# A change to a kernel

A Trainium2 kernel in raw Bass. Each change is traced through the code before it is run; then its result is given, and at the end why.

## The inputs

From the reference program:

~~~python
kernel_name = 'mk_metaformer_d1_conv_nchw128_r2_2fcd9e'
~~~

The reference program's inputs, by name, type and shape:

~~~text
x: float32 [4, 64, 32, 32]
L0_conv_offset_w: float32 [18, 64, 3, 3]
L0_conv_offset_b: float32 [18]
L0_conv_mask_w: float32 [9, 64, 3, 3]
L0_conv_mask_b: float32 [9]
L0_conv_weight: float32 [64, 64, 3, 3]
L0_conv_bn_gamma: float32 [64]
L0_conv_bn_beta: float32 [64]
L0_conv_bn_mean: float32 [64]
L0_conv_bn_var: float32 [64]
L0_ffn_sigma: float32 [16]
L0_ffn_phi: float32 [2048, 16]
L0_ffn_M_u: float32 [4, 3, 64, 64]
L0_ffn_M_phi_plus: float32 [4, 16, 64, 64]
L0_ffn_M_phi_minus: float32 [4, 16, 64, 64]
L0_ffn_log_weights: float32 [4]
L0_ffn_gumbel: float32 [4]
~~~

## The kernel

This version passes the check below. Parts that the changes do not touch are left out, as marked.

~~~python
import numpy as np
import concourse.bass as bass
from concourse import mybir
from contextlib import ExitStack
F32, F16, I32 = mybir.dt.float32, mybir.dt.float16, mybir.dt.int32
ALU, ACT, AX = mybir.AluOpType, mybir.ActivationFunctionType, mybir.AxisListType
P = 128
B, C, H, W = 4, 64, 32, 32
T = H * W
BP = B // 2
NJ = T // (2 * P)
NQ = BP * NJ
NR = 2 * NQ
BLK = 4
TAPS = 9
NOFF = 3 * TAPS
NCH = 32
ROW = 4 * C
SIDE = H + 1
PH, PW = H + 2, W + 2
K = 16
HALF = T // 2
BRANCHES = 4
HLEN = HALF + 2
HPAD = P + 2
HROW = HPAD + HALF + 2
START = 2
LN1_EPS, LN2_EPS, BN_EPS = 1e-6, 1e-5, 1e-5
U_SCALE = 32.0
PHI_SCALE = 256.0
NSLOT = 4
SEGS = [(0, HALF // 8), (HALF // 8, HALF // 4), (HALF // 4, HALF // 2), (HALF // 2, HALF)]
RSQRT_SEED = float(0x5F3759DF)
TAP_HALVES = (range(0, 5), range(5, 9))
NCOL = P + 1
WARM_UP = 6
PASSES = [(n, tuple(range(n % NJ + 1))) for n in range(NQ - 1)] + [(NQ - 1, tuple(range(NJ - 1))), (NQ - 1, (NJ - 1,))]
def metaformer_kernel(nc, x, offset_w, offset_b, mask_w, mask_b, weight, gamma, beta, mean, var,
                      sigma, phi, m_u, m_plus, m_minus, log_weights, gumbel, ident_in, grid_in, first_row_in, out):
    ctx = ExitStack()
    with ctx:
        def sb(name, shape, dt=F32):
            return ctx.enter_context(nc.sbuf_tensor(name, shape, dt))
        def sem(name):
            return ctx.enter_context(nc.semaphore(name))
        def dram(name, shape, dt=F32):
            return nc.dram_tensor(name, shape, dt, kind="Internal").ap()
        def ap(a, offset, dims):
            return bass.AP(a.tensor, offset, dims)
        padded = dram("padded", [B, PH, PW, C])
        table = [dram(f"corner_table{i}", [2 * SIDE * SIDE, ROW]) for i in range(BP)]
# ... lines 52 to 54 left out
        ident, swap = ident_swap[:, 0, :], ident_swap[:, 1, :]
# ... lines 56 to 59 left out
        ones = sb("ones", [K, P])
# ... lines 61 to 64 left out
        w_raw = sb("w_raw", [C, C * TAPS])
        w_scaled = sb("w_scaled", [C, TAPS * C])
        w_main = sb("w_main", [P, 5, C])
        bn_col = sb("bn_col", [C, 2])
        bn_row = sb("bn_row", [P, 4, C])
        x_both = sb("x_both", [P, 2 * BP * T])
        x_ch = x_both[:, 0:BP * T].rearrange("c (b t) -> c b t", b=BP)
# ... lines 72 to 88 left out
        G = sb("G", [P, BLK, TAPS, ROW])
        V = sb("V", [P, 2, TAPS * C])
# ... lines 91 to 96 left out
        st2 = sb("st2", [P, 6, 2])
# ... lines 98 to 102 left out
        phi_sb = sb("phi_sb", [P, NJ, 2, K])
        f_max = sb("f_max", [K, 4])
        f_rows = sb("f_rows", [K, 2, 2, HROW], F16)
        f_diag = sb("f_diag", [K, K])
        sig = sb("sig", [P, 4, K])
        f_scale = sb("f_scale", [P, K])
# ... lines 109 to 119 left out
        bank = [ctx.enter_context(nc.psum_tensor(f"bank{i}", [P, 512], F32)) for i in range(8)]
        conv_ps, acc_ps = bank[0:2], bank[2:4]
        val_ps, tail_ps, off_ps = bank[4:6], bank[6], bank[7]
        y_ps = tail_ps[:, 256:256 + 2 * C]
        s_x = [sem(f"s_x{i}") for i in range(BP)]
        s_ident, s_const, s_woff, s_w, s_bn, s_phi, s_mats, s_small = (
            sem(n) for n in ("s_ident", "s_const", "s_woff", "s_w", "s_bn", "s_phi", "s_mats", "s_small"))
# ... lines 127 to 131 left out
        woff_ready, woff_turned, woff_copied = sem("woff_ready"), sem("woff_turned"), sem("woff_copied")
        w_ready, w_turned, w_copied = sem("w_ready"), sem("w_turned"), sem("w_copied")
        phi_turned, f_rows_ready, f_rows_stored = sem("phi_turned"), sem("f_rows_ready"), sem("f_rows_stored")
        diag_ready, f_scale_ready, f_scale_done = sem("diag_ready"), sem("f_scale_ready"), sem("f_scale_done")
# ... lines 136 to 154 left out
        N_SMALL = 3
        block = ctx.enter_context(nc.Block())
        @block.sync
        def _(sp):
            sp.dma_start(ident_swap[:], ident_in).then_inc(s_ident, 16)
            for bp in range(BP):
                sp.dma_start(x_ch[:, bp, :], ap(x, bp * 2 * C * T, [[T, P], [1, T]])).then_inc(s_x[bp], 16)
            sp.dma_start(w_off_raw[0:2 * TAPS, :], ap(offset_w, 0, [[C * TAPS, 2 * TAPS], [1, C * TAPS]])).then_inc(s_woff, 16)
            sp.dma_start(w_off_raw[2 * TAPS:NOFF, :], ap(mask_w, 0, [[C * TAPS, TAPS], [1, C * TAPS]])).then_inc(s_woff, 16)
# ... lines 164 to 166 left out
            sp.dma_start(off_bias[:, 2 * TAPS:NOFF], ap(mask_b, 0, [[0, P], [1, TAPS]])).then_inc(s_const, 16)
            sp.dma_start(sig[:, 0, :], ap(sigma, 0, [[0, P], [1, K]])).then_inc(s_small, 16)
            sp.dma_start(br[:, 0, :], ap(log_weights, 0, [[0, P], [1, BRANCHES]])).then_inc(s_small, 16)
            sp.dma_start(br[:, 1, :], ap(gumbel, 0, [[0, P], [1, BRANCHES]])).then_inc(s_small, 16)
# ... lines 171 to 176 left out
            for col in (0, PW - 1):
                sp.dma_start(ap(padded, edge + col * C, [[PH * edge, B], [edge, H], [1, C]]),
                             zeros[:, 0:C]).then_inc(border_stored, 16)
            sp.dma_start(phi_sb[:], ap(phi, 0, [[2 * K, P], [2 * P * K, NJ], [1, 2 * K]])).then_inc(s_phi, 16)
            sp.wait_ge(border_stored, 16 * (2 * B + 2))
            def store_table(bp):
                sp.wait_ge(n_ready, bp + 1)
                for j in range(NJ):
                    for b2 in range(2):
                        b = 2 * bp + b2
                        dst = ap(padded, ((b * PH + 1 + H - 8 * (j + 1)) * PW + 1) * C, [[edge, 8], [2 * C, 16], [1, 2 * C]])
                        sp.dma_start(dst, n_store[:, 4 * bp + j, b2, :, :]).then_inc(padded_stored[bp], 16)
                sp.wait_ge(padded_stored[bp], 16 * 2 * NJ)
                for b2 in range(2):
                    for cy in range(2):
# ... lines 192 to 194 left out
            def load_matrices():
                for i, m in enumerate((m_plus, m_minus)):
                    for kh in range(2):
                        for r in range(BRANCHES):
                            sp.dma_start(m_raw[C * kh:C * kh + C, r, i, :, :],
                                          ap(m, (r * K + 8 * kh) * C * C, [[C, C], [C * C, 8], [1, C]])).then_inc(s_mats, 16)
                for half in range(2):
                    for r in range(BRANCHES):
                        sp.dma_start(mu_raw[C * half:C * half + C, r, :],
                                      ap(m_u, r * 3 * C * C, [[C, C], [C * C, 3], [1, C]])).then_inc(s_mats, 16)
# ... lines 205 to 218 left out
            for m, (n, j2s) in enumerate(PASSES):
                ncol = 2 + P * (n % NJ - j2s[0] + 1)
                seg0, nseg = unit_ranges(n % NJ)
                with sp.Fori(0, 2) as i:
                    for kk in range(8):
                        slot = kk % NSLOT
                        sp.wait_ge(filt_used[slot], START + 4 * m + 2 * i + kk // NSLOT)
                        k = 8 * i + kk
                        sp.dma_start(ring_h[:, slot].rearrange("s p h c -> s (p h) c")[:, :, 0:ncol],
                                     ap(hankel, k * 4 * HROW + HPAD - 2 - (P - 1), [[1, P], [HROW, 4], [1, ncol]])
                                     ).then_inc(filt_loaded[slot], 16)
                        sp.dma_start(ring_m[:, slot, 0:(3 * nseg - 1) * C],
                                     ap(mix_d, k * C * 12 * C + seg0 * 3 * C, [[C, 2], [12 * C, C], [1, (3 * nseg - 1) * C]])
                                     ).then_inc(filt_loaded[slot], 16)
        @block.gpsimd
        def _(pool):
            pool.memset(zeros[:], 0.0).then_inc(zeroed, 1)
            pool.memset(n_pad[:], 0.0)
            pool.memset(w_off[:], 0.0).then_inc(zeroed, 1)
            pool.memset(uT[:, :, :, 0:1], 0.0).then_inc(zeroed, 1)
            for bp in range(BP):
                pool.wait_ge(table_stored[bp], 16 * 4)
                with pool.Fori(0, NJ // 2) as i:
                    for h in range(2):
                        q = 4 * bp + 2 * i + h
                        pool.wait_ge(idx_ready, q + 1)
                        for k in range(BLK):
                            pool.wait_ge(v_ready[k % 2], START + 2 * q + k // 2 - 1)
                            pool.sem_inc(pool_marks, 1)
                            for tap in range(TAPS):
                                pool.indirect_dma_start(
                                    G[:, k, tap, :], None, table[bp],
                                    bass.IndirectOffsetOnAxis(ap=idx[:, h, k, tap:tap + 1], axis=0)
                                ).then_inc(gathered[k], 16)
        @block.vector
        def _(dve):
            steps = [0]
            def chain(ins):
                steps[0] += 1
                ins.then_inc(dve_step, 1)
                dve.wait_ge(dve_step, steps[0])
            def rsqrt(y, v, t):
                link(dve.tensor_scalar(t.bitcast(I32), v.bitcast(I32), 1, None, ALU.logical_shift_right))
                link(dve.tensor_scalar(y.bitcast(I32), t.bitcast(I32), -1.0, RSQRT_SEED, ALU.mult, ALU.add))
                for _ in range(3):
                    link(dve.scalar_tensor_tensor(t, y, -0.5, y, ALU.mult, ALU.mult))
                    link(dve.tensor_tensor(t, t, v, ALU.mult))
                    link(dve.scalar_tensor_tensor(y, t, 1.5, y, ALU.add, ALU.mult))
# ... lines 267 to 272 left out
            for bp in range(BP):
                dve.wait_ge(s_x[bp], 16)
                dve.tensor_copy(x_rev[:, bp, :], x_ch[:, bp, ::-1]).then_inc(x_reversed, 1)
            dve.wait_ge(s_woff, 32)
            raw = w_off_raw[:].rearrange("o (c t) -> o t c", t=TAPS)
# ... lines 278 to 281 left out
            for bp in range(BP):
# ... lines 283 to 297 left out
                last.then_inc(n_ready, 1)
            def offsets(bp):
                dve.wait_ge(off_turned, bp + 1)
                for b2 in range(2):
                    dst = offs[:, 4 * bp:4 * bp + 4, b2::2, :].rearrange("s (g j) p n -> s g (j p) n", g=2)
                    src = off_ps[:, 256 * b2:256 * b2 + 256].rearrange("s (m g n) -> s g m n", m=4, g=2)
                    last = dve.tensor_tensor(dst, grid[:].rearrange("s (g m) n -> s g m n", g=2), src[:, :, :, 0:NOFF], ALU.subtract)
                last.then_inc(off_copied, 1)
            def masks(bp):
                m = mask[:, 4 * bp:4 * bp + 4].rearrange("s q k t -> s (q k t)")
                dve.wait_ge(mask_exp, bp + 1)
                link(dve.tensor_scalar(m, m, 1.0, None, ALU.add))
                link(dve.reciprocal(m, m))
            def positions(q, slot):
                o = offs[:, q] if isinstance(q, int) else offs[:, bass.ds(q, 1)].rearrange("s o k n -> s (o k) n")
                mk = mask[:, q] if isinstance(q, int) else mask[:, bass.ds(q, 1)].rearrange("s o k n -> s (o k) n")
                pk = pos[:].rearrange("s k t a -> s k (t a)")
                link(dve.tensor_scalar(pk, o[:, :, 0:2 * TAPS], 0.0, float(H + 1), ALU.max, ALU.min))
                link(dve.tensor_copy(pos_i[:], pos[:]))
                link(dve.tensor_tensor(corner[:], pos_i[:], pos[:], ALU.is_gt))
                link(dve.tensor_tensor(corner[:], pos_i[:], corner[:], ALU.subtract))
                link(dve.tensor_scalar(corner[:], corner[:], float(H), None, ALU.min))
                dve.tensor_tensor(frac[:], pos[:], corner[:], ALU.subtract)
                link(dve.scalar_tensor_tensor(idx_f[:], corner[:, :, :, 0], float(SIDE), corner[:, :, :, 1], ALU.mult, ALU.add))
                dve.tensor_tensor(idx[:, slot], idx_f[:], first_row[:].unsqueeze(2).broadcast_to([P, BLK, TAPS]), ALU.add
                                  ).then_inc(idx_ready, 1)
                link(dve.tensor_scalar(anti[:], frac[:], -1.0, 1.0, ALU.mult, ALU.add))
                dve.tensor_tensor(my[:, 0], mk, anti[:, :, :, 0], ALU.mult)
                link(dve.tensor_tensor(my[:, 1], mk, frac[:, :, :, 0], ALU.mult))
                for cy in range(2):
                    dve.tensor_tensor(wts[:, slot, :, :, 2 * cy], my[:, cy], anti[:, :, :, 1], ALU.mult)
                    last = dve.tensor_tensor(wts[:, slot, :, :, 2 * cy + 1], my[:, cy], frac[:, :, :, 1], ALU.mult)
                link(last)
            dve.wait_ge(s_small, 16 * N_SMALL)
            link(dve.tensor_tensor(br[:, 2, :], br[:, 0, :], br[:, 1, :], ALU.add))
            link(dve.tensor_reduce(br[:, 3, 0:1], br[:, 2, :], AX.X, ALU.max))
            dve.tensor_scalar(br[:, 4, :], br[:, 2, :], br[:, 3, 0:1], None, ALU.subtract).then_inc(br_ready, 1)
            for r in range(BRANCHES):
                dve.memset(br[:, 8, r:r + 1], float(BRANCHES - r))
            rsqrt(sig[:, 1, :], sig[:, 0, :], sig[:, 2, :])
            link(dve.tensor_tensor(sig[:, 1, :], sig[:, 1, :], sig[:, 0, :], ALU.mult))
            offsets(0)
            masks(0)
            positions(0, 0)
            dve.wait_ge(s_w, 16)
            dve.wait_ge(s_bn, 16 * 6)
            bn = bn_row[C:C + 1]
            tmp = expo[C:C + 1]
            link(dve.tensor_scalar(bn_col[:, 1:2], bn_col[:, 1:2], BN_EPS, None, ALU.add))
            rsqrt(st2[0:C, 0, 0:1], bn_col[:, 1:2], st2[0:C, 1, 0:1])
            link(dve.tensor_tensor(bn_col[:, 0:1], bn_col[:, 0:1], st2[0:C, 0, 0:1], ALU.mult))
            dve.tensor_scalar(w_scaled[:].rearrange("o (t c) -> o t c", t=TAPS),
                              w_raw[:].rearrange("o (c t) -> o t c", t=TAPS), bn_col[:, 0:1], None, ALU.mult
                              ).then_inc(w_ready, 1)
            link(dve.tensor_scalar(bn[:, 3, :], bn[:, 3, :], BN_EPS, None, ALU.add))
            rsqrt(tmp[:, 0, :], bn[:, 3, :], tmp[:, 1, :])
            link(dve.tensor_tensor(bn[:, 0, :], bn[:, 0, :], tmp[:, 0, :], ALU.mult))
            link(dve.tensor_tensor(bn[:, 2, :], bn[:, 2, :], bn[:, 0, :], ALU.mult))
            dve.tensor_tensor(w_main[C:C + 1, 4, :], bn[:, 1, :], bn[:, 2, :], ALU.subtract).then_inc(w_ready, 1)
            dve.wait_ge(br_exp, 1)
            link(dve.reciprocal(br[:, 3, 2:3], br[:, 3, 1:2]))
            link(dve.tensor_scalar(br[:, 6, :], br[:, 5, :], br[:, 3, 2:3], None, ALU.mult))
            link(dve.tensor_reduce(br[:, 3, 3:4], br[:, 6, :], AX.X, ALU.max))
            link(dve.scalar_tensor_tensor(br[:, 7, :], br[:, 6, :], br[:, 3, 3:4], br[:, 8, :], ALU.is_ge, ALU.mult))
            link(dve.tensor_reduce(br[:, 3, 0:1], br[:, 7, :], AX.X, ALU.max))
            link(dve.tensor_scalar(br[:, 7, :], br[:, 7, :], br[:, 3, 0:1], None, ALU.is_equal))
            link(dve.tensor_tensor(br[:, 7, :], br[:, 7, :], br[:, 6, :], ALU.subtract))
            link(dve.tensor_tensor(br[:, 9, :], br[:, 7, :], br[:, 6, :], ALU.add))
            for r in range(BRANCHES):
                for sign in range(2):
                    last = dve.tensor_scalar(w_diag[:, r, sign, :], ident, br[:, 9, r:r + 1], 1.0 - 2.0 * sign, ALU.mult, ALU.mult)
            last.then_inc(w_diag_ready, 1)
            dve.wait_ge(phi_turned, 1)
            for par in range(2):
                last = dve.tensor_reduce(f_max[:, 2 + par:3 + par], bank[par][0:K, :], AX.X, ALU.max, apply_absolute_value=True)
            link(last)
            link(dve.tensor_tensor(f_max[:, 0:1], f_max[:, 2:3], f_max[:, 3:4], ALU.max))
            link(dve.tensor_scalar(f_max[:, 0:1], f_max[:, 0:1], 1e-30, 1.0 / PHI_SCALE, ALU.max, ALU.mult))
            link(dve.reciprocal(f_max[:, 1:2], f_max[:, 0:1]))
            for par in range(2):
                row = f_rows[:, par, :, HPAD:HPAD + HALF]
                link(dve.tensor_scalar(row[:, 0, :], bank[par][0:K, :], f_max[:, 1:2], None, ALU.mult))
                last = dve.scalar_tensor_tensor(row[:, 1, :], bank[par][0:K, :], f_max[:, 1:2], row[:, 0, :], ALU.mult, ALU.subtract)
            last.then_inc(f_rows_ready, 1)
            link(dve.reciprocal(f_max[:, 2:3], f_max[:, 1:2]))
            dve.tensor_scalar(f_diag[:], ident[0:K, 0:K], f_max[:, 2:3], None, ALU.mult).then_inc(diag_ready, 1)
            rsqrt(sig[:, 3, :], sig[:, 1, :], sig[:, 2, :])
            link(dve.tensor_tensor(sig[:, 3, :], sig[:, 3, :], sig[:, 1, :], ALU.mult))
            dve.wait_ge(f_scale_ready, 1)
            dve.scalar_tensor_tensor(f_scale[:], bank[4][:, 0:K], 1.0 / U_SCALE, sig[:, 3, :], ALU.mult, ALU.mult
                                     ).then_inc(f_scale_done, 1)
            def weigh(q, slot, p, b2):
                k = 2 * p + b2
                dve.wait_ge(gathered[k], 16 * TAPS * (q + 1))
                g = G[:, k].rearrange("s t (n c) -> s (t n) c", c=C)
                w = wts[:, slot, k].rearrange("s t n -> s (t n)").unsqueeze(2).broadcast_to([P, 4 * TAPS, C])
                link(dve.tensor_tensor(g, g, w, ALU.mult))
                link(dve.tensor_tensor(G[:, k, :, 0:2 * C], G[:, k, :, 0:2 * C], G[:, k, :, 2 * C:4 * C], ALU.add))
                if b2 == 0:
                    dve.wait_ge(val_turned, START + 2 * q + p)
                dve.tensor_tensor(V[:, b2].rearrange("s (t c) -> s t c", c=C), G[:, k, :, 0:C], G[:, k, :, C:2 * C], ALU.add
                                  ).then_inc(v_ready[b2], 1)
            def finish(q, p):
                r = 2 * q + p
                xs = x_tok[:, bass.ds(q, 1), p].rearrange("s o b c -> s (o b) c")
                x2 = x2_tok[:, bass.ds(r, 1)].rearrange("s o b c -> s (o b) c")
                hi = u_hi[:, bass.ds(q, 1), :, p].rearrange("s o b c -> s (o b) c")
                lo = u_lo[:, bass.ds(q, 1), :, p].rearrange("s o b c -> s (o b) c")
                u = u_tok[:].rearrange("s (b c) -> s b c", b=2)
                dve.wait_ge(y_exp, r + 1)
                link(dve.tensor_scalar(expo[:], expo[:], 1.0, None, ALU.add))
                link(dve.reciprocal(sil[:], expo[:]))
                dve.tensor_tensor(sil[:], y_ps.rearrange("s (b c) -> s b c", b=2), sil[:], ALU.mult).then_inc(y_used, 1)
                dve.wait_ge(y_used, START + r + 1)
                link(dve.tensor_tensor(x2, xs, sil[:], ALU.add))
                dve.sem_inc(dve_marks, 1)
                link(dve.tensor_reduce(st2[:, 0, :], x2, AX.X, ALU.add))
                link(dve.tensor_scalar(st2[:, 1, :], st2[:, 0, :], 1.0 / C, None, ALU.mult))
                link(dve.tensor_tensor(cen[:], x2, st2[:, 1, :].unsqueeze(2).broadcast_to([P, 2, C]), ALU.subtract))
                link(dve.tensor_tensor(sq[:], cen[:], cen[:], ALU.mult))
                link(dve.tensor_reduce(st2[:, 2, :], sq[:], AX.X, ALU.add))
                link(dve.tensor_scalar(st2[:, 3, :], st2[:, 2, :], 1.0 / C, LN2_EPS, ALU.mult, ALU.add))
                rsqrt(st2[:, 4, :], st2[:, 3, :], st2[:, 5, :])
                dve.wait_ge(u_turned, START + r)
                link(dve.tensor_tensor(u, cen[:],
                                       st2[:, 4, :].unsqueeze(2).broadcast_to([P, 2, C]), ALU.mult))
                link(dve.tensor_scalar(hi, u, U_SCALE, None, ALU.mult))
                dve.scalar_tensor_tensor(lo, u, U_SCALE, hi, ALU.mult, ALU.subtract).then_inc(u_ready, 1)
            def quarter(q, slot, last=False):
                if not last:
                    positions(q + 1, 1 - slot)
                weigh(q, slot, 1, 0)
                finish(q, 0)
                weigh(q, slot, 1, 1)
                if not last:
                    weigh(q + 1, 1 - slot, 0, 0)
                finish(q, 1)
                if not last:
                    weigh(q + 1, 1 - slot, 0, 1)
            offsets(1)
            masks(1)
            weigh(0, 0, 0, 0)
            weigh(0, 0, 0, 1)
            quarter(0, 0)
            per_loop = LINKS_PER_QUARTER * 2
            with dve.Fori(0, NQ // 2 - 1) as i:
                at0 = steps[0]
                def link(ins, i=i, at0=at0):
                    steps[0] += 1
                    ins.then_inc(dve_step, 1)
                    dve.wait_ge(dve_step, steps[0] + per_loop * i)
                quarter(2 * i + 1, 1)
                quarter(2 * i + 2, 0)
                assert steps[0] - at0 == per_loop, (steps[0] - at0)
            steps[0] += per_loop * (NQ // 2 - 2)
            link = chain
            quarter(NQ - 1, 1, last=True)
        @block.scalar
        def _(act):
            act.dma_start(w_raw[:], ap(weight, 0, [[C * TAPS, C], [1, C * TAPS]])).then_inc(s_w, 16)
            for i, v in enumerate((gamma, var)):
                act.dma_start(bn_col[:, i:i + 1], ap(v, 0, [[1, C], [1, 1]])).then_inc(s_bn, 16)
            for i, v in enumerate((gamma, beta, mean, var)):
                act.dma_start(bn_row[C:C + 1, i, :], ap(v, 0, [[C, 1], [1, C]])).then_inc(s_bn, 16)
            for s in (u_copied, *conv_copied):
                act.sem_inc(s, START)
            for g in range(4):
                bp, jj = divmod(g, 2)
                act.wait_ge(x_turned, g + 1)
                act.copy(x_tok[:, 4 * bp + 2 * jj:4 * bp + 2 * jj + 2].rearrange("s q p b c -> s (q p b c)"),
                         bank[g][:]).then_inc(x_copied, 1)
            act.wait_ge(woff_turned, 1)
            act.wait_ge(zeroed, 2)
            act.copy(w_off[:, :, 0:NOFF], bank[6][:, 0:TAPS * NOFF].rearrange("c (t n) -> c t n", t=TAPS)).then_inc(woff_copied, 1)
            def lay_out_normalised(bp):
                for jj in range(2):
                    act.wait_ge(n_turned, 2 * bp + jj + 1)
                    for p in range(2):
                        last = act.copy(n_pad[:, bp, 17 - 16 * jj:33 - 16 * jj, 2 - p:2 - p + W - 1:2],
                                        bank[2 + jj][:, 256 * p:256 * p + 256].rearrange("c (y x) -> c y x", x=16))
                    last.then_inc(n_copied, 1)
            def lay_out_offsets(bp):
                act.wait_ge(off_done, bp + 1)
                if bp:
                    act.wait_ge(off_turned, bp)
                act.copy(off_ch[:, 0, :], bank[0][:])
                act.copy(off_ch[:, 1, :], bank[1][:]).then_inc(off_laid, 1)
            def exp_masks(bp):
                act.wait_ge(off_copied, bp + 1)
                qs = slice(4 * bp, 4 * bp + 4)
                act.activation(mask[:, qs].rearrange("s q k t -> s (q k) t"),
                               offs[:, qs].rearrange("s q k n -> s (q k) n")[:, :, 2 * TAPS:NOFF], ACT.Exp).then_inc(mask_exp, 1)
            lay_out_normalised(0)
            act.wait_ge(br_ready, 1)
            act.activation(br[:, 5, :], br[:, 4, :], ACT.Exp, accum_out=br[:, 3, 1:2]).then_inc(br_exp, 1)
            lay_out_offsets(0)
            exp_masks(0)
            lay_out_normalised(1)
            lay_out_offsets(1)
            act.wait_ge(w_turned, 1)
            act.copy(w_main[:, 0:4, :], bank[6][:, 0:4 * C].rearrange("k (t o) -> k t o", t=4))
            act.copy(w_main[0:C, 4, :], bank[6][0:C, 4 * C:5 * C]).then_inc(w_copied, 1)
            exp_masks(1)
            for r in range(BRANCHES):
                for par in range(2):
                    act.wait_ge(mats_summed, 3 * r + par + 1)
                    if par == 0 and r >= 2:
                        act.wait_ge(mats_stored[r % 2], 32)
                    sums = bank[par][:].rearrange("d (k e) -> d k e", k=8)
                    if par == 0:
                        act.copy(m_out[:, r % 2, :, 2, :], sums)
                    act.copy(m_out[:, r % 2, :, par, :], sums).then_inc(mats_ready, 1)
                act.wait_ge(mats_summed, 3 * r + 3)
                act.copy(mu[:, 3 - r].rearrange("d i e -> d (i e)"), bank[2][:, 0:3 * C]).then_inc(mu_ready, 1)
            def copy_values(r):
                act.wait_ge(val_turned, START + r + 1)
                for b2 in range(2):
                    act.copy(vT[:, b2, 0:4, :], val_ps[b2][:].rearrange("k (m s) -> k m s", m=4))
                act.copy(vT[0:C, :, 4, :], tail_ps[0:C, 0:256].rearrange("k (b s) -> k b s", b=2)).then_inc(val_copied, 1)
            def exp_y(r):
                act.wait_ge(y_done, r + 1)
                act.wait_ge(y_used, START + r)
                act.activation(expo[:], y_ps.rearrange("s (b c) -> s b c", b=2), ACT.Exp, scale=-1.0).then_inc(y_exp, 1)
            def copy_tokens(q, i):
                act.wait_ge(u_turned, START + 2 * q + i + 1)
                act.copy(uT[:, bass.ds(i, 1), q // NJ, 1 + P * (q % NJ):1 + P * (q % NJ) + P].rearrange("c o a -> c (o a)"),
                         val_ps[0][:, 0:P]).then_inc(u_copied, 1)
            copy_values(0)
            exp_y(0)
            copy_tokens(0, 0)
            copy_values(1)
            exp_y(1)
            copy_tokens(0, 1)
            act.wait_ge(f_scale_done, 1)
            def copy_products(m, kk, i):
                for b2 in range(2):
                    act.wait_ge(conv_done[b2], 16 * m + 8 * i + kk + 1)
                    act.sem_inc(act_marks, 1)
                    for src in range(2):
                        half = slice(C * src, C * src + C)
                        c = conv_ps[b2][half, :]
                        first, stride = ((1, NCOL), (NCOL, 1 - NCOL))[src]
                        c = bass.AP(c.tensor, c.offset + first, [c.ap[0], [stride, 2], [1, P]])
                        last = act.activation(u_conv[half, kk % 2, b2], c, ACT.Copy, scale=f_scale[half, bass.ds(8 * i + kk, 1)])
                    last.then_inc(conv_copied[b2], 1)
            for m, (n, j2s) in enumerate(PASSES):
                def half_pass(i):
                    r = hosted(m, i)
                    for kk in range(8):
                        copy_products(m, kk, i)
                        if r is not None and kk == VALUES_AT:
                            copy_values(r)
                        if r is not None and kk == Y_AT:
                            exp_y(r)
                        if r is not None and kk == TOKENS_AT:
                            copy_tokens(n + 1 if m < NQ - 2 else NQ - 1, r % 2 if isinstance(r, int) else i)
                run_halves(act, m, half_pass)
                if j2s[-1] == n % NJ:
                    act.wait_ge(filt_used[NSLOT - 1], START + 4 * (m + 1))
                    if n >= 2:
                        act.wait_ge(out_stored[n % 2], 16 * (n // 2))
                    act.copy(o_sb[:, n % 2, :].rearrange("e (a p) -> e p a", p=2),
                             acc_ps[n % 2][:, 0:2 * P].rearrange("e (p a) -> e p a", p=2)).then_inc(out_copied, 1)
                    act.wait_ge(out_copied, n + 1)
                    act.dma_start(ap(out, (n // NJ) * 2 * C * T + 2 * P * (n % NJ), [[T, P], [1, 2 * P]]),
                                  o_sb[:, n % 2, :]).then_inc(out_stored[n % 2], 16)
            for stored in out_stored:
                act.wait_ge(stored, 16 * NQ // 2)
        @block.tensor
        def _(pe):
# ... lines 568 to 570 left out
            for g in range(4):
# ... lines 572 to 574 left out
                for j2 in range(2):
                    for p in range(2):
                        t = T - 255 - 256 * (2 * jj + j2) - p
                        last = pe.transpose(bank[g][:, P * (2 * j2 + p):P * (2 * j2 + p) + P], x_rev[:, bp, t:t + 255:2], ident)
                last.then_inc(x_turned, 1)
            pe.wait_ge(woff_ready, 1)
            for t in range(TAPS):
                last = pe.transpose(bank[6][:, NOFF * t:NOFF * t + NOFF], w_off_dup[:, t].rearrange("o h c -> o (h c)"),
                                    ident[0:NOFF, 0:NOFF])
            last.then_inc(woff_turned, 1)
            def keep_warm(n):
                for _ in range(n):
                    pe.matmul(val_ps[0][:], ident, x_ch[:, 0, 0:512], start=True, stop=True)
            def turn_normalised(bp):
                pe.wait_ge(n_ready, bp + 1)
                pe.wait_ge(x_copied, 4)
                for jj in range(2):
                    for j2 in range(2):
                        for p in range(2):
                            last = pe.transpose(bank[2 + jj][:, 256 * p + P * (1 - j2):256 * p + P * (1 - j2) + P],
                                                n_tok[:, 4 * bp + 2 * jj + j2, p].rearrange("s b c -> s (b c)"), ident)
                    last.then_inc(n_turned, 1)
            def convolve_offsets(bp):
                pe.wait_ge(n_copied, 2 * (bp + 1))
                if bp:
                    pe.wait_ge(off_laid, bp)
                pe.wait_ge(woff_copied, 1)
                for t in range(len(TAP_HALVES[0])):
                    for b2 in range(2):
                        for tg in range(2):
                            if t == len(TAP_HALVES[tg]):
                                continue
                            tap = TAP_HALVES[tg][t]
                            dy, dx = divmod(tap, 3)
                            for jj in range(2):
                                half = slice(C * b2, C * b2 + C)
                                y0, x0 = 18 - 16 * jj - dy, 2 - dx
                                a = n_pad[half, bp, y0:y0 + 16, x0:x0 + W - 1:2]
                                a = bass.AP(a.tensor, a.offset, [a.ap[0], [1, 2], *a.ap[1:]])
                                group = NCH * (2 * tg + jj)
                                last = pe.matmul(bank[b2][group:group + NCH, :], w_off[half, tap, :], a,
                                                 start=(t == 0), stop=(tap == TAP_HALVES[tg][-1]))
                last.then_inc(off_done, 1)
            def turn_offsets(bp):
                pe.wait_ge(off_laid, bp + 1)
                if bp:
                    pe.wait_ge(off_copied, bp)
                for b2 in range(2):
                    for j2 in range(2):
                        for p in range(2):
                            col = 64 * (4 * b2 + 2 * j2 + p)
                            src = 256 * (1 - p) + P * (1 - j2)
                            last = pe.matmul(off_ps[:, col:col + 64], off_ch[:, b2, src:src + P], fold, start=True, stop=True)
                last.then_inc(off_turned, 1)
            keep_warm(WARM_UP)
            turn_normalised(0)
            keep_warm(2)
            convolve_offsets(0)
            turn_offsets(0)
            turn_normalised(1)
            keep_warm(2)
            convolve_offsets(1)
            turn_offsets(1)
            pe.wait_ge(w_ready, 2)
            for m in range(5):
                rows = min(P, (TAPS - 2 * m) * C)
                last = pe.transpose(bank[6][0:rows, C * m:C * m + C], w_scaled[:, P * m:P * m + rows], ident[0:C, 0:C])
            last.then_inc(w_turned, 1)
            pe.wait_ge(off_laid, 2)
            pe.wait_ge(s_phi, 16)
            for par in range(2):
                for j in range(NJ):
                    last = pe.transpose(bank[par][0:K, P * j:P * j + P], phi_sb[:, j, par, :], ident)
            last.then_inc(phi_turned, 1)
            pe.wait_ge(diag_ready, 1)
            pe.matmul(val_ps[0][:, 0:K], ones[:], f_diag[:], start=True, stop=True).then_inc(f_scale_ready, 1)
            pe.wait_ge(w_diag_ready, 1)
            pe.wait_ge(s_mats, 16 * 6 * BRANCHES)
            for r in range(BRANCHES):
                for par in range(2):
                    if r:
                        pe.wait_ge(mats_ready, 2 * r - 1 + par)
                    pe.matmul(bank[par][:], w_diag[:, r, 0, :], m_raw[:, r, 0].rearrange("d k e -> d (k e)"),
                              start=(r == 0), stop=False, skip_group_check=True)
                    pe.matmul(bank[par][:], w_diag[:, r, par, :], m_raw[:, r, 1].rearrange("d k e -> d (k e)"),
                              start=False, stop=(r == BRANCHES - 1), skip_group_check=True).then_inc(mats_summed, 1)
                if r:
                    pe.wait_ge(mu_ready, r)
                pe.matmul(bank[2][:, 0:3 * C], w_diag[:, r, 0, :], mu_raw[:, r, :], start=(r == 0),
                          stop=(r == BRANCHES - 1), skip_group_check=True).then_inc(mats_summed, 1)
            def turn_values(r):
                for b2 in range(2):
                    pe.wait_ge(v_ready[b2], START + r + 1)
                pe.wait_ge(y_used, START + r)
                pe.wait_ge(u_copied, START + r)
                for b2 in range(2):
                    for m in range(4):
                        pe.transpose(val_ps[b2][:, P * m:P * m + P], V[:, b2, P * m:P * m + P], ident)
                    last = pe.transpose(tail_ps[0:C, P * b2:P * b2 + P], V[:, b2, 4 * P:4 * P + C], ident)
                last.then_inc(val_turned, 1)
            def convolve_values(r):
                pe.wait_ge(val_copied, r + 1)
                for b2 in range(2):
                    for m in range(5):
                        rows = min(P, (TAPS - 2 * m) * C + 1)
                        last = pe.matmul(y_ps[:, C * b2:C * b2 + C], vT[0:rows, b2, m, :], w_main[0:rows, m, :],
                                         start=(m == 0), stop=(m == 4))
                last.then_inc(y_done, 1)
            def turn_tokens(r):
                pe.wait_ge(u_ready, r + 1)
                pe.matmul(val_ps[0][:, 0:P], u_tok[:], swap, start=True, stop=True).then_inc(u_turned, 1)
            pe.wait_ge(w_copied, 1)
            pe.wait_ge(f_scale_done, 1)
            pe.wait_ge(zeroed, 3)
            turn_values(0)
            convolve_values(0)
            turn_tokens(0)
            turn_values(1)
            convolve_values(1)
            turn_tokens(1)
            for m, (n, j2s) in enumerate(PASSES):
                bp, j = divmod(n, NJ)
                seg0, nseg = unit_ranges(j)
                acc = acc_ps[n % 2]
                opens, closes = j2s[0] == 0, j2s[-1] == j
                ranges = [(s, max(SEGS[s][0], P * j) - P * j, min(SEGS[s][1], P * j + P) - P * j)
                          for s in range(seg0, seg0 + nseg)]
                def convolve(kk, i):
                    slot = kk % NSLOT
                    pe.wait_ge(filt_loaded[slot], 32 * (4 * m + 2 * i + kk // NSLOT + 1))
                    for b2 in range(2):
                        pe.wait_ge(conv_copied[b2], START + 16 * m + 8 * i + kk)
                        for j2 in j2s:
                            c0 = 1 + P * (j - j2)
                            for e, (u, part) in enumerate(((u_hi, 0), (u_hi, 1), (u_lo, 0))):
                                h = ring_h[:, slot, :, part, c0:c0 + NCOL]
                                last = pe.matmul(conv_ps[b2][:, 0:2 * NCOL].rearrange("c (t a) -> c t a", t=2),
                                                 u[:, NJ * bp + j2, b2].rearrange("s p c -> s (p c)"), h,
                                                 start=(j2 == j2s[0] and e == 0), stop=(j2 == j2s[-1] and e == 2))
                        last.then_inc(conv_done[b2], 1)
                def mix(kk, i):
# ... lines 716 to 720 left out
                    for s, a0, a1 in ranges:
                        for p in range(2):
                            for b2 in range(2):
                                first = ((s - seg0) * 3 + p) * C
                                last = pe.matmul(acc[C * b2:C * b2 + C, P * p + a0:P * p + a1], ring_m[:, slot, first:first + C],
                                                 u_conv[:, kk % 2, b2, p, a0:a1], start=start and p == 0, stop=False,
                                                 skip_group_check=True)
                    last.then_inc(filt_used[slot], 1)
                if opens and n >= 2:
                    pe.wait_ge(out_copied, n - 1)
# ... lines 731 to 744 left out
                def half_pass(i):
                    r = hosted(m, i)
                    for kk in range(8):
                        convolve(kk, i)
                        if kk:
                            mix(kk - 1, i)
                        if r is not None and kk == VALUES_AT:
                            turn_values(r)
                        if r is not None and kk == Y_AT:
                            convolve_values(r)
                        if r is not None and kk == TOKENS_AT:
                            turn_tokens(r)
                    mix(7, i)
                run_halves(pe, m, half_pass)
LINKS_PER_QUARTER = 61
VALUES_AT, Y_AT, TOKENS_AT = 1, 3, 7
def hosted(m, i):
    if m < NQ - 2:
        return 2 * m + 2 + i
    return {(NQ - 2, 1): NR - 2, (NQ - 1, 0): NR - 1}.get((m, i))
def run_halves(engine, m, body):
    if m < NQ - 2:
        with engine.Fori(0, 2) as i:
            body(i)
    else:
        for i in range(2):
            body(i)
def unit_ranges(j):
    hit = [s for s, (a, b) in enumerate(SEGS) if a < P * (j + 1) and b > P * j]
    return hit[0], len(hit)
_INS = ['x', 'L0_conv_offset_w', 'L0_conv_offset_b', 'L0_conv_mask_w', 'L0_conv_mask_b', 'L0_conv_weight',
        'L0_conv_bn_gamma', 'L0_conv_bn_beta', 'L0_conv_bn_mean', 'L0_conv_bn_var', 'L0_ffn_sigma', 'L0_ffn_phi',
        'L0_ffn_M_u', 'L0_ffn_M_phi_plus', 'L0_ffn_M_phi_minus', 'L0_ffn_log_weights', 'L0_ffn_gumbel']
def constants():
    s = P - 1 - np.arange(P)
    grid = np.zeros((P, 2 * NJ, NOFF), np.float32)
    for j in range(NJ):
        for p in range(2):
            for t in range(TAPS):
                grid[:, 2 * j + p, 2 * t] = H + 1 - (8 * j + s // 16 + t // 3)
                grid[:, 2 * j + p, 2 * t + 1] = W + 1 - (2 * (s % 16) + p + t % 3)
    first = np.array([k % 2 * SIDE * SIDE for k in range(BLK)], np.float32)
    return {"ident": np.stack([np.eye(P), np.eye(P)[::-1], np.tile(np.eye(C), (2, 2))], 1).astype(np.float32), "grid": grid, "first_row": np.tile(first, (P, 1))}
def kernel(**inputs):
# ... lines 789 to 794 left out
    for name, a in [(n, inputs[n]) for n in _INS] + list(constants().items()):
        a = _np.ascontiguousarray(a)
        arrays[f"in_{name}_dram"] = a
        args.append(nc.dram_tensor(f"in_{name}_dram", a.shape, _mybir.dt.from_np(a.dtype), kind="ExternalInput").ap())
    args.append(nc.dram_tensor("out_0_dram", (B, C, H, W), _mybir.dt.float32, kind="ExternalOutput").ap())
# ... lines 800 to 803 left out
~~~

## The check

Each version is built for the chip and then run in the instruction-level simulator with its race detector on. The run must end, and the outputs must be finite and agree with the reference within bounds. A version can fail by a data race, a semaphore race, a deadlock, NaN or inf, wrong values, a read of memory that it has not written, or a refusal by the build. The simulator fills memory that was never written with NaN and refuses most reads of bytes that still belong to an earlier tile. The race detector takes semaphore waits and drains, with what follows from them, as order. Queue order serves between TensorE's matmuls and transposes, except in the row-tile case below; on another engine it does not order a compute instruction's write after an earlier compute instruction's read, whatever the distance. It also counts as data races, when nothing orders them, two engines on one PSUM bank and 32-partition quadrant, reads included; two matmuls from different row tiles of one tiling mode into one bank and quadrant; and two Pool instructions in which different Q7 cores both read or both write the same 16 partitions, the cores being counted from each operand's start partition. A wait on an engine's compute instruction covers its earlier compute instructions. Most reads of SBUF or PSUM bytes last written under another tensor's name are refused, padding included.

## Change 1, to the kernel above

~~~diff
--- before.py
+++ after.py
@@ -33,8 +33,8 @@
 RSQRT_SEED = float(0x5F3759DF)
 TAP_HALVES = (range(0, 5), range(5, 9))
 NCOL = P + 1
-WARM_UP = 6
-PASSES = [(n, tuple(range(n % NJ + 1))) for n in range(NQ - 1)] + [(NQ - 1, tuple(range(NJ - 1))), (NQ - 1, (NJ - 1,))]
+WARM_UP, WARM_UP_UNITS = 9, 5
+PASSES = [(n, tuple(range(n % NJ + 1))) for n in range(NQ)]
 def metaformer_kernel(nc, x, offset_w, offset_b, mask_w, mask_b, weight, gamma, beta, mean, var,
                       sigma, phi, m_u, m_plus, m_minus, log_weights, gumbel, ident_in, grid_in, first_row_in, out):
     ctx = ExitStack()
@@ -336,24 +336,19 @@
                 dve.memset(br[:, 8, r:r + 1], float(BRANCHES - r))
             rsqrt(sig[:, 1, :], sig[:, 0, :], sig[:, 2, :])
             link(dve.tensor_tensor(sig[:, 1, :], sig[:, 1, :], sig[:, 0, :], ALU.mult))
-            offsets(0)
-            masks(0)
-            positions(0, 0)
-            dve.wait_ge(s_w, 16)
+            rsqrt(sig[:, 3, :], sig[:, 1, :], sig[:, 2, :])
+            link(dve.tensor_tensor(sig[:, 3, :], sig[:, 3, :], sig[:, 1, :], ALU.mult))
             dve.wait_ge(s_bn, 16 * 6)
             bn = bn_row[C:C + 1]
             tmp = expo[C:C + 1]
-            link(dve.tensor_scalar(bn_col[:, 1:2], bn_col[:, 1:2], BN_EPS, None, ALU.add))
-            rsqrt(st2[0:C, 0, 0:1], bn_col[:, 1:2], st2[0:C, 1, 0:1])
-            link(dve.tensor_tensor(bn_col[:, 0:1], bn_col[:, 0:1], st2[0:C, 0, 0:1], ALU.mult))
-            dve.tensor_scalar(w_scaled[:].rearrange("o (t c) -> o t c", t=TAPS),
-                              w_raw[:].rearrange("o (c t) -> o t c", t=TAPS), bn_col[:, 0:1], None, ALU.mult
-                              ).then_inc(w_ready, 1)
             link(dve.tensor_scalar(bn[:, 3, :], bn[:, 3, :], BN_EPS, None, ALU.add))
             rsqrt(tmp[:, 0, :], bn[:, 3, :], tmp[:, 1, :])
             link(dve.tensor_tensor(bn[:, 0, :], bn[:, 0, :], tmp[:, 0, :], ALU.mult))
             link(dve.tensor_tensor(bn[:, 2, :], bn[:, 2, :], bn[:, 0, :], ALU.mult))
             dve.tensor_tensor(w_main[C:C + 1, 4, :], bn[:, 1, :], bn[:, 2, :], ALU.subtract).then_inc(w_ready, 1)
+            offsets(0)
+            masks(0)
+            positions(0, 0)
             dve.wait_ge(br_exp, 1)
             link(dve.reciprocal(br[:, 3, 2:3], br[:, 3, 1:2]))
             link(dve.tensor_scalar(br[:, 6, :], br[:, 5, :], br[:, 3, 2:3], None, ALU.mult))
@@ -367,25 +362,28 @@
                 for sign in range(2):
                     last = dve.tensor_scalar(w_diag[:, r, sign, :], ident, br[:, 9, r:r + 1], 1.0 - 2.0 * sign, ALU.mult, ALU.mult)
             last.then_inc(w_diag_ready, 1)
+            dve.wait_ge(s_w, 16)
+            dve.wait_ge(s_bn, 16 * 6)
+            link(dve.tensor_scalar(bn_col[:, 1:2], bn_col[:, 1:2], BN_EPS, None, ALU.add))
+            rsqrt(st2[0:C, 0, 0:1], bn_col[:, 1:2], st2[0:C, 1, 0:1])
+            link(dve.tensor_tensor(bn_col[:, 0:1], bn_col[:, 0:1], st2[0:C, 0, 0:1], ALU.mult))
+            dve.tensor_scalar(w_scaled[:].rearrange("o (t c) -> o t c", t=TAPS),
+                              w_raw[:].rearrange("o (c t) -> o t c", t=TAPS), bn_col[:, 0:1], None, ALU.mult
+                              ).then_inc(w_ready, 1)
             dve.wait_ge(phi_turned, 1)
             for par in range(2):
-                last = dve.tensor_reduce(f_max[:, 2 + par:3 + par], bank[par][0:K, :], AX.X, ALU.max, apply_absolute_value=True)
+                last = dve.tensor_reduce(f_max[:, 2 + par:3 + par], val_ps[par][0:K, :], AX.X, ALU.max, apply_absolute_value=True)
             link(last)
             link(dve.tensor_tensor(f_max[:, 0:1], f_max[:, 2:3], f_max[:, 3:4], ALU.max))
             link(dve.tensor_scalar(f_max[:, 0:1], f_max[:, 0:1], 1e-30, 1.0 / PHI_SCALE, ALU.max, ALU.mult))
             link(dve.reciprocal(f_max[:, 1:2], f_max[:, 0:1]))
             for par in range(2):
                 row = f_rows[:, par, :, HPAD:HPAD + HALF]
-                link(dve.tensor_scalar(row[:, 0, :], bank[par][0:K, :], f_max[:, 1:2], None, ALU.mult))
-                last = dve.scalar_tensor_tensor(row[:, 1, :], bank[par][0:K, :], f_max[:, 1:2], row[:, 0, :], ALU.mult, ALU.subtract)
+                link(dve.tensor_scalar(row[:, 0, :], val_ps[par][0:K, :], f_max[:, 1:2], None, ALU.mult))
+                last = dve.scalar_tensor_tensor(row[:, 1, :], val_ps[par][0:K, :], f_max[:, 1:2], row[:, 0, :], ALU.mult, ALU.subtract)
             last.then_inc(f_rows_ready, 1)
             link(dve.reciprocal(f_max[:, 2:3], f_max[:, 1:2]))
             dve.tensor_scalar(f_diag[:], ident[0:K, 0:K], f_max[:, 2:3], None, ALU.mult).then_inc(diag_ready, 1)
-            rsqrt(sig[:, 3, :], sig[:, 1, :], sig[:, 2, :])
-            link(dve.tensor_tensor(sig[:, 3, :], sig[:, 3, :], sig[:, 1, :], ALU.mult))
-            dve.wait_ge(f_scale_ready, 1)
-            dve.scalar_tensor_tensor(f_scale[:], bank[4][:, 0:K], 1.0 / U_SCALE, sig[:, 3, :], ALU.mult, ALU.mult
-                                     ).then_inc(f_scale_done, 1)
             def weigh(q, slot, p, b2):
                 k = 2 * p + b2
                 dve.wait_ge(gathered[k], 16 * TAPS * (q + 1))
@@ -423,22 +421,28 @@
                                        st2[:, 4, :].unsqueeze(2).broadcast_to([P, 2, C]), ALU.mult))
                 link(dve.tensor_scalar(hi, u, U_SCALE, None, ALU.mult))
                 dve.scalar_tensor_tensor(lo, u, U_SCALE, hi, ALU.mult, ALU.subtract).then_inc(u_ready, 1)
-            def quarter(q, slot, last=False):
-                if not last:
-                    positions(q + 1, 1 - slot)
+            def quarter(q, slot):
+                positions(q + 1, 1 - slot)
                 weigh(q, slot, 1, 0)
                 finish(q, 0)
                 weigh(q, slot, 1, 1)
-                if not last:
-                    weigh(q + 1, 1 - slot, 0, 0)
+                weigh(q + 1, 1 - slot, 0, 0)
                 finish(q, 1)
-                if not last:
-                    weigh(q + 1, 1 - slot, 0, 1)
+                weigh(q + 1, 1 - slot, 0, 1)
+            weigh(0, 0, 0, 0)
+            weigh(0, 0, 0, 1)
+            dve.wait_ge(f_scale_ready, 1)
+            dve.scalar_tensor_tensor(f_scale[:], bank[3][:, 0:K], 1.0 / U_SCALE, sig[:, 3, :], ALU.mult, ALU.mult
+                                     ).then_inc(f_scale_done, 1)
+            positions(1, 1)
+            weigh(0, 0, 1, 0)
+            finish(0, 0)
+            weigh(0, 0, 1, 1)
             offsets(1)
             masks(1)
-            weigh(0, 0, 0, 0)
-            weigh(0, 0, 0, 1)
-            quarter(0, 0)
+            finish(0, 1)
+            weigh(1, 1, 0, 0)
+            weigh(1, 1, 0, 1)
             per_loop = LINKS_PER_QUARTER * 2
             with dve.Fori(0, NQ // 2 - 1) as i:
                 at0 = steps[0]
@@ -451,7 +455,10 @@
                 assert steps[0] - at0 == per_loop, (steps[0] - at0)
             steps[0] += per_loop * (NQ // 2 - 2)
             link = chain
-            quarter(NQ - 1, 1, last=True)
+            weigh(NQ - 1, 1, 1, 0)
+            finish(NQ - 1, 0)
+            weigh(NQ - 1, 1, 1, 1)
+            finish(NQ - 1, 1)
         @block.scalar
         def _(act):
             act.dma_start(w_raw[:], ap(weight, 0, [[C * TAPS, C], [1, C * TAPS]])).then_inc(s_w, 16)
@@ -497,7 +504,6 @@
             act.wait_ge(w_turned, 1)
             act.copy(w_main[:, 0:4, :], bank[6][:, 0:4 * C].rearrange("k (t o) -> k t o", t=4))
             act.copy(w_main[0:C, 4, :], bank[6][0:C, 4 * C:5 * C]).then_inc(w_copied, 1)
-            exp_masks(1)
             for r in range(BRANCHES):
                 for par in range(2):
                     act.wait_ge(mats_summed, 3 * r + par + 1)
@@ -526,6 +532,7 @@
             exp_y(0)
             copy_tokens(0, 0)
             copy_values(1)
+            exp_masks(1)
             exp_y(1)
             copy_tokens(0, 1)
             act.wait_ge(f_scale_done, 1)
@@ -550,7 +557,7 @@
                         if r is not None and kk == Y_AT:
                             exp_y(r)
                         if r is not None and kk == TOKENS_AT:
-                            copy_tokens(n + 1 if m < NQ - 2 else NQ - 1, r % 2 if isinstance(r, int) else i)
+                            copy_tokens(n + 1, i)
                 run_halves(act, m, half_pass)
                 if j2s[-1] == n % NJ:
                     act.wait_ge(filt_used[NSLOT - 1], START + 4 * (m + 1))
@@ -584,7 +591,7 @@
             last.then_inc(woff_turned, 1)
             def keep_warm(n):
                 for _ in range(n):
-                    pe.matmul(val_ps[0][:], ident, x_ch[:, 0, 0:512], start=True, stop=True)
+                    pe.matmul(bank[6][:], ident, x_ch[:, 0, 0:512], start=True, stop=True)
             def turn_normalised(bp):
                 pe.wait_ge(n_ready, bp + 1)
                 pe.wait_ge(x_copied, 4)
@@ -626,13 +633,19 @@
                             src = 256 * (1 - p) + P * (1 - j2)
                             last = pe.matmul(off_ps[:, col:col + 64], off_ch[:, b2, src:src + P], fold, start=True, stop=True)
                 last.then_inc(off_turned, 1)
+            pe.wait_ge(woff_copied, 1)
             keep_warm(WARM_UP)
             turn_normalised(0)
-            keep_warm(2)
+            keep_warm(1)
             convolve_offsets(0)
             turn_offsets(0)
             turn_normalised(1)
-            keep_warm(2)
+            pe.wait_ge(s_phi, 16)
+            for par in range(2):
+                for j in range(NJ):
+                    last = pe.transpose(val_ps[par][0:K, P * j:P * j + P], phi_sb[:, j, par, :], ident)
+            last.then_inc(phi_turned, 1)
+            keep_warm(1)
             convolve_offsets(1)
             turn_offsets(1)
             pe.wait_ge(w_ready, 2)
@@ -641,13 +654,6 @@
                 last = pe.transpose(bank[6][0:rows, C * m:C * m + C], w_scaled[:, P * m:P * m + rows], ident[0:C, 0:C])
             last.then_inc(w_turned, 1)
             pe.wait_ge(off_laid, 2)
-            pe.wait_ge(s_phi, 16)
-            for par in range(2):
-                for j in range(NJ):
-                    last = pe.transpose(bank[par][0:K, P * j:P * j + P], phi_sb[:, j, par, :], ident)
-            last.then_inc(phi_turned, 1)
-            pe.wait_ge(diag_ready, 1)
-            pe.matmul(val_ps[0][:, 0:K], ones[:], f_diag[:], start=True, stop=True).then_inc(f_scale_ready, 1)
             pe.wait_ge(w_diag_ready, 1)
             pe.wait_ge(s_mats, 16 * 6 * BRANCHES)
             for r in range(BRANCHES):
@@ -662,6 +668,8 @@
                     pe.wait_ge(mu_ready, r)
                 pe.matmul(bank[2][:, 0:3 * C], w_diag[:, r, 0, :], mu_raw[:, r, :], start=(r == 0),
                           stop=(r == BRANCHES - 1), skip_group_check=True).then_inc(mats_summed, 1)
+            pe.wait_ge(diag_ready, 1)
+            pe.matmul(bank[3][:, 0:K], ones[:], f_diag[:], start=True, stop=True).then_inc(f_scale_ready, 1)
             def turn_values(r):
                 for b2 in range(2):
                     pe.wait_ge(v_ready[b2], START + r + 1)
@@ -684,13 +692,14 @@
                 pe.wait_ge(u_ready, r + 1)
                 pe.matmul(val_ps[0][:, 0:P], u_tok[:], swap, start=True, stop=True).then_inc(u_turned, 1)
             pe.wait_ge(w_copied, 1)
-            pe.wait_ge(f_scale_done, 1)
             pe.wait_ge(zeroed, 3)
             turn_values(0)
             convolve_values(0)
             turn_tokens(0)
             turn_values(1)
             convolve_values(1)
+            for _ in range(WARM_UP_UNITS):
+                pe.matmul(bank[1][:], ident, x_both[:, 3072:3584], start=True, stop=True)
             turn_tokens(1)
             for m, (n, j2s) in enumerate(PASSES):
                 bp, j = divmod(n, NJ)
@@ -759,11 +768,9 @@
 LINKS_PER_QUARTER = 61
 VALUES_AT, Y_AT, TOKENS_AT = 1, 3, 7
 def hosted(m, i):
-    if m < NQ - 2:
-        return 2 * m + 2 + i
-    return {(NQ - 2, 1): NR - 2, (NQ - 1, 0): NR - 1}.get((m, i))
+    return 2 * m + 2 + i if m < NQ - 1 else None
 def run_halves(engine, m, body):
-    if m < NQ - 2:
+    if m < NQ:
         with engine.Fori(0, 2) as i:
             body(i)
     else:
~~~

### Trace

1. The diff in order.
- `WARM_UP` 6→9, new `WARM_UP_UNITS` = 5; `PASSES` becomes 8 undivided passes.
- DVE: `sig[:, 3]` rsqrt earlier; `bn_row` work before `offsets(0)`; `w_scaled` after `w_diag`; phi maximum and rows read `val_ps` (banks 4, 5) instead of banks 0, 1; `f_scale` read from bank 3 and moved after two `weigh` calls.
- DVE: `quarter` loses `last`; quarter 0 and quarter 7 written out; `offsets(1)`/`masks(1)` before `finish(0, 1)`.
- ACT: `exp_masks(1)` between `copy_values(1)` and `exp_y(1)`; `copy_tokens(n + 1, i)`.
- PE: `keep_warm` into bank 6 behind `woff_copied`; phi transposes into banks 4, 5 after `turn_normalised(1)`; `f_scale` matmul into bank 3 after the matrix sums; `f_scale_done` wait removed; five matmuls into bank 1 from `x_both[:, 3072:3584]`.
- `hosted` and `run_halves` cover 8 passes.

2. Bank 6. ACT reads it in `act.copy(w_off...)`, which raises `woff_copied`. PE now waits for 1 before `keep_warm(9)`. Can that wait hang? ACT needs `x_turned`, `woff_turned` and `zeroed` ≥ 2, all issued before it by PE and Pool. The later single warm-ups precede the `w_scaled` transposes in TensorE order, and ACT's `w_main` copies wait on `w_turned`. `turn_values` on this bank comes after `w_copied`. Closed.

3. Banks 4, 5. With `keep_warm` moved, the phi transposes are the first printed writers. All 512 columns of 16 rows are written (j = 0..3), and DVE waits on `phi_turned`. The next PE write is `turn_values(0)`, behind `v_ready[b2] >= START + 1`. That needs DVE's `weigh(0, 0, 0, b2)`, after the `f_rows` reads on the same engine; a wait covers earlier ones. Each DVE instruction has one tensor from PSUM, with SBUF beside it; legal.

4. Banks 0 to 2 after the phi move. `convolve_offsets(1)` waits `off_laid` 1, and the matrix sums keep `pe.wait_ge(off_laid, 2)`, so ACT has read banks 0, 1. Bank 2 is freed by `n_copied` 4. Closed.

5. Bank 3. Old reader: ACT's `lay_out_normalised(1)`, covered by `n_copied` 4 in `convolve_offsets(1)`. The new matmul writes `[0:128, 0:16]` with K = 16 from `ones` and `f_diag` after `diag_ready`. DVE reads it after `f_scale_ready`. Could pass 1, using `acc_ps[1]` = bank 3, overtake this read now that `f_scale_done` is gone on PE? `turn_values(1)` needs `v_ready[0]` = START + 2, raised by `weigh(0, 0, 1, 0)` after the `f_scale` instruction. It precedes pass 0. ACT keeps its own `f_scale_done` wait before reading `f_scale`. `sig[:, 3]` is linked earlier. Closed.

6. `w_ready`: the bias row gives 1 and `w_scaled` gives 2; PE waits only for 2. DVE reaches `w_scaled` after `offsets(0)`, `masks(0)` and `br_exp`. PE issues `turn_offsets(0)` before its wait; ACT raises `br_exp` after `lay_out_normalised(0)`, with `br_ready` produced before `offsets(0)`. No cycle. `s_bn` has six increments of 16, matching 96. The scratch in `st2` and `expo` is linked.

7. DVE startup against PE and ACT. DVE does `weigh(0,0,0,0)`, `weigh(0,0,0,1)`, then waits `f_scale_ready`. PE needs `mats_ready`/`mu_ready` from ACT, and ACT no longer stops at `exp_masks(1)` before the sums. Phi rows have already been released to whoever stores them. No dependency on later DVE work is printed; the SP ordering here is partly left out.
Next, `weigh(0,0,1,0)` waits `val_turned` START + 1, from `turn_values(0)`. `finish(0,0)` waits `y_exp` 1 and `u_turned` START, then raises `u_ready` 1. `turn_tokens(0)` and `copy_tokens(0,0)` follow.

8. Does late `offsets(1)` deadlock? `weigh(0,0,1,1)` makes both `v_ready` START + 2, so `turn_values(1)` runs given `y_used` START + 1 and `u_copied` START + 1. DVE runs `offsets(1)` (`off_turned` 2; `turn_offsets(1)` needed only `off_copied` 1) and raises `off_copied` 2. ACT, after `copy_values(1)`, runs `exp_masks(1)`, giving `mask_exp` 2; DVE's `masks(1)` proceeds, and `finish(0,1)` waits `y_exp` 2, which ACT issues next. Closed. Bank 7 has no other printed user. Masks 4..7 are first needed by `positions(4, 0)` in the loop; `positions(1, 1)` touches entry 1, disjoint from ACT's writes.

9. Gathers and slots. Unit 2 now has `weigh(1,1,0,0)` after `finish(0,1)`; it waits `gathered[0]` = 288 and `val_turned` START + 2. Pool for q = 1, k = 0 needs `v_ready[0]` START + 1, met long before. `positions(2, 0)` rewrites `idx` slot 0 after all four gathers of q = 0 were waited for. Closed.

10. Loop counts. `positions` 9 links, four `weigh` 8, two `finish` 2·22 = 44: 61, equal to `LINKS_PER_QUARTER`. Loop i = 0, 1, 2 covers quarters 1..6; quarter 6 does `positions(7, 1)` and both p = 0 weighs. The tail does p = 1 weighs and both finishes. The step correction stays 2·122 for two extra trips.

11. Bank 1 warm-up. The last earlier reader is ACT's copy of the r = 3 sums. `convolve_values(0)` waited `val_copied` 1, whose ACT copies follow that read, and a wait covers earlier instructions. Pass 0 writes bank 1 later in TensorE order with a start flag. The read `x_both[:, 3072:3584]` lies within 4096 columns and is 512 wide. Who wrote it? `x_ch` takes 0..2047; the definition of `x_rev` is left out, as is any reuse of this tensor. If the second half is `x_rev`, columns 3072.. are image pair 1, written by DVE before `x_turned`. A later writer into those columns cannot be seen; `m_out` would fit below 3072. No printed line contradicts the read, and its result is overwritten.

12. Passes. Each m has 16 values of k, four per slot: `filt_used` START + 4m + 2i + kk//4 and `filt_loaded` 32·(4m + 2i + kk//4 + 1) hold for m = 0, 3, 7. At m = 7, `ncol` = 2 + 512 and j2 = 0..3, the shape pass 3 already has. `conv_done` reaches 16·7 + 16 = 128, matching ACT.

13. Hosting: m = 0 gives r = 2, 3; m = 3 gives 8, 9; m = 6 gives 14, 15; m = 7 gives None. Pass 7 reads `u_hi` of quarter 7, ready through `turn_tokens(15)` at the end of pass 6. Pass 6 reads quarter 6, done in pass 5. `copy_tokens(n + 1, i)` at m = 6 writes q = 7. `u_copied` totals START + 16. `run_halves` always loops, with register forms already used for m < 6. Start flags in `mix` and the closing lines are left out; n = 7 now opens and closes in one pass as n = 3 does.

14. Output: at n = 7, ACT waits `filt_used[3]` START + 32 and `out_stored[1]` 48, both reached; final waits need 64 = 16·4.

15. No fault follows from the printed lines. The riskiest access is the bank 1 warm-up reading `x_both`; the bank side is closed by `pe.wait_ge(val_copied, r + 1)`, the operand side rests on unseen layout. The next riskiest, bank 3 without the PE wait on `f_scale_done`, is closed by `v_ready` in `turn_values(1)`. Forecast: a pass.

Verdict before the run: it passes the check (chance of passing: 84 in 100).

### Result

The version passed the check.

## Why change 1 passed

A near version deadlocked:

~~~text
DeadlockException: Deadlock detected!
simulate(): machine quiescent with 61 timeline(s) still parked — deadlock:
  core 0 I-132: parked on SemWait { wait: SyncWait { sync_type: semaphore, id: 136, ant_name: Some("mats_ready"), wait_mode: sem_ge_imm, wait_value: Some(2), wait_reg: None }, receive_overhead_ns: 0 }
  core 0 I-2521: parked on SemWait { wait: SyncWait { sync_type: semaphore, id: 132, ant_name: Some("f_scale_ready"), wait_mode: sem_ge_imm, wait_value: Some(1), wait_reg: None }, receive_overhead_ns: 7 }
[cut]
~~~

From that version to this one:

~~~diff
--- before.py
+++ after.py
@@ -505,5 +505,4 @@
             act.copy(w_main[:, 0:4, :], bank[6][:, 0:4 * C].rearrange("k (t o) -> k t o", t=4))
             act.copy(w_main[0:C, 4, :], bank[6][0:C, 4 * C:5 * C]).then_inc(w_copied, 1)
-            exp_masks(1)
             for r in range(BRANCHES):
                 for par in range(2):
@@ -534,4 +533,5 @@
             copy_tokens(0, 0)
             copy_values(1)
+            exp_masks(1)
             exp_y(1)
             copy_tokens(0, 1)
~~~

The easiest place to break was the three-engine start-up. DVE runs `offsets(1)` only after `dve.wait_ge(f_scale_ready, 1)`, as it did before the change. PE now gives `f_scale_ready` only after the matrix sums, and from r = 1 those wait for `mats_ready`, which ACT raises. ACT's `exp_masks(1)` waits for `off_copied` 2, which `offsets(1)` raises. With `exp_masks(1)` ahead of ACT's sums, the circle closes: DVE on PE, PE on ACT, ACT on DVE.

The near version had that order. Its message shows the DVE leg, `f_scale_ready` at 1. The other printed wait, `mats_ready` at 2, is likely a consumer of the stored sums in left-out lines: PE would park first at r = 1, par = 0, on value 1, likely in the cut part.

This version puts `exp_masks(1)` after `copy_values(1)`. By then `weigh(0, 0, 1, 1)` is done and `offsets(1)` can run. It also stays before `copy_tokens(0, 1)`, which matters because `masks(1)` precedes `finish(0, 1)`, and `copy_tokens(0, 1)` needs the `u_ready` that `finish(0, 1)` raises. Its place before `exp_y(1)` is not required: `exp_y(1)` waits only for `y_done` 2 and for `y_used` START + 1 from `finish(0, 0)`. The rule is from the code: each engine's stream stops at its wait, and no wait may depend on a later instruction of the same stream.

In the kernel before the change, PE issued the `f_scale_ready` matmul before the sums, so the early `exp_masks(1)` closed no circle.

The trace in hindsight. Steps 7 and 8 decided it: ACT "no longer stops at `exp_masks(1)` before the sums", and after `copy_values(1)` it meets `off_copied` 2 in time for `masks(1)`. Step 7 did not spell out the circle that the old place would have closed.

The recount agrees: 9 + 8 + 44 = 61 links, `gathered[0]` 288, `conv_done` 128.

Step 11 guessed the layout of `x_rev` and `m_out` within `x_both`; steps 7 and 13 also touched left-out ordering in SP and `mix`. The pass settles for the simulator that the `x_both[:, 3072:3584]` read is allowed and that the undivided last pass works. It settles nothing about the chip.

To carry over. When start-up work is reordered across engines, follow each wait to its producer and list what that producer's stream must pass first. Here, moving the `f_scale_ready` matmul behind the sums on PE, with `offsets(1)` still behind that wait on DVE, required `exp_masks(1)` to leave its place ahead of the sums.
